# A change to a kernel

A Trainium2 kernel in raw Bass. Each change is traced through the code before it is run; then its result is given, and at the end why.

## The inputs

The reference program's inputs, by name, type and shape:

~~~text
L0_attn_inp: float32 [4, 2048, 512]
L0_attn_W_in: float32 [512, 2048]
L0_attn_conv_w: float32 [4, 1, 1024]
L0_attn_conv_b: float32 [1024]
L0_attn_W_x: float32 [1024, 32]
L0_attn_W_dt: float32 [1024, 1024]
L0_attn_b_dt: float32 [1024]
L0_attn_W_out: float32 [1024, 512]
L0_attn_A: float32 [1024, 16]
L0_attn_D: float32 [1024]
L0_ffn_W_r: float32 [512, 512]
L0_ffn_W_k: float32 [512, 512]
L0_ffn_W_v: float32 [512, 512]
L0_ffn_mu_r: float32 [512]
L0_ffn_mu_k: float32 [512]
~~~

## The kernel

This version passes the check below. Parts that the changes do not touch are left out, as marked.

~~~python
from contextlib import ExitStack
import concourse.bass as bass
from concourse import mybir
F32 = mybir.dt.float32
F32R = mybir.dt.float32r
ALU = mybir.AluOpType
ACT = mybir.ActivationFunctionType
P = 128
BATCH, SEQ, DM = 4, 2048, 512
DI, DS, KC = 1024, 16, 4
EPS = 1e-5
NB = DM // P
ND = DI // P
PAD_L, PAD_R = 1, 2
FT = 512
FJ = FT // P
FC = SEQ // FT
NX = FC
T = 256
TJ = T // P
TH = T + PAD_L + PAD_R
MC = SEQ // T
SG = 4
SD = 2
NG = DS // SG
NU = NG * ND
NC = 4
NH = 8
NM = 4
NL = 4
NA = 3
NP = 3
ROW = SEQ + PAD_L + PAD_R
def ffn_phase(nc, name, x_in, w_r, w_k, w_v, mu_r, mu_k, out, ahead, hT_pad=None):
# ... lines 35 to 37 left out
    with ExitStack() as ctx:
        def sb(n, shape, dt=F32):
            return ctx.enter_context(nc.sbuf_tensor(f"{name}_{n}", shape, dt))
        def sem(n):
            return ctx.enter_context(nc.semaphore(f"{name}_{n}"))
        ident = sb("ident", [P, P])
# ... lines 44 to 75 left out
        ps_kr = [ctx.enter_context(nc.psum_tensor(f"{name}_ps_kr{n}", [P, 512], F32)) for n in range(2)]
        ps_v = [ctx.enter_context(nc.psum_tensor(f"{name}_ps_v{n}", [P, 512], F32)) for n in range(FJ)]
        ps_t = [ctx.enter_context(nc.psum_tensor(f"{name}_ps_t{n}", [P, 512], F32)) for n in range(2)]
# ... lines 79 to 125 left out
        W_ORDER = (1, 0, 2)
        def groups(nth, of=range(NB)):
            return [(NB * nth + o, W_ORDER[nth], o) for o in of]
        def over_chunks(eng, prologue, body):
            if prologue:
                prologue()
            with eng.Fori(0, BATCH - 1) as b:
                for c in range(FC):
                    body(b, c, FC * b + c, 0)
            for c in range(FC):
                body(BATCH - 1, c, FC * (BATCH - 1) + c, FC - c)
        def norms_before_2(i, left):
            return 2 * i + 3 - {1: 2, 2: 1}.get(left, 0)
# ... lines 139 to 199 left out
            def power(which, k):
                pool.wait_ge(s_ve, k + 1)
                nc.gpsimd.tensor_tensor(rstd[:, which], ve[:, which], half[:, :], ALU.pow).then_inc(s_rs, 1)
            def shift(i, slot):
                pool.wait_ge(s_tc, NB * (i + 1))
                pool.wait_ge(s_prev, i + 1)
                pool.wait_ge(s_xr, i)
                nc.gpsimd.tensor_tensor(dsh[:, :, :], xhT[:, slot, :, 1:FT + 1], xhT[:, slot, :, 0:FT],
                                        ALU.subtract).then_inc(s_dsh, 1)
            def first_shift():
                pool.wait_ge(s_prev, 1)
                for f in range(NB):
                    pool.wait_ge(s_tc, f + 1)
                    nc.gpsimd.tensor_tensor(dsh[:, f, :], xhT[:, 0, f, 1:FT + 1], xhT[:, 0, f, 0:FT],
                                            ALU.subtract).then_inc(s_dsh0, 1)
            def prologue():
                power(0, 0)
                first_shift()
                power(0, 1)
                shift(1, 1)
                power(0, 2)
            def body(b, c, i, left):
                if left == 0 or left > 2:
                    shift(i + 2, c % 2)
                if mixer:
                    power(1, norms_before_2(i, left))
                if left == 0 or left > 3:
                    power(0, norms_before_2(i, left) + 1 if mixer else i + 3)
            over_chunks(pool, prologue, body)
        @block.scalar
        def _(act):
            def copy_weights(nth, of=range(NB)):
                for g, n, o in groups(nth, of):
                    act.wait_ge(s_wt, g + 1)
                    nc.scalar.activation(w_hi[:, n, o, :], ps_t[o % 2][:, :], ACT.Copy).then_inc(s_wh, 1)
            def first_high_xk():
                for f in range(NB):
                    act.wait_ge(s_mk, f + 1)
                    nc.scalar.activation(xk_hi[:, f, :], mix[:, f, :], ACT.Copy).then_inc(s_hi0, 1)
            def copy_xhT(i, slot, seq_start):
                if not (isinstance(i, int) and i < 2):
                    act.wait_ge(s_xr, i - 1)
                if seq_start:
                    nc.scalar.activation(xhT[:, slot, :, 0], ident[:, 0:NB], ACT.Copy, scale=0.0).then_inc(s_prev, 1)
                else:
                    act.wait_ge(s_tc, NB * i)
                    nc.scalar.activation(xhT[:, slot, :, 0], xhT[:, 1 - slot, :, FT], ACT.Copy).then_inc(s_prev, 1)
                for f in range(NB):
                    act.wait_ge(s_t, NB * i + f + 1)
                    nc.scalar.activation(xhT[:, slot, f, 1:FT + 1], ps_t[f % 2][:, :], ACT.Copy).then_inc(s_tc, 1)
            def high_xk(i):
                if not (isinstance(i, int) and i == 0):
                    act.wait_ge(s_kr, 2 * NB * i - NB)
                act.wait_ge(s_mk, NB * (i + 1))
                nc.scalar.activation(xk_hi[:, :, :], mix[:, :, :], ACT.Copy).then_inc(s_hi, 1)
            def high_xr(i):
                if not (isinstance(i, int) and i == 0):
                    act.wait_ge(s_kr, 2 * NB * i)
                act.wait_ge(s_mr, NB * (i + 1))
                nc.scalar.activation(xr_hi[:, :, :], mix[:, :, :], ACT.Copy).then_inc(s_hi, 1)
            def copy_k(i, tiles=range(NB)):
                for d in tiles:
                    act.wait_ge(s_kr, 2 * NB * i + d + 1)
                    nc.scalar.activation(ka[:, d, :], ps_kr[d % 2][:, :], ACT.Relu).then_inc(s_kre, 1)
                    act.wait_ge(s_kre, 2 * NB * i + d + 1)
                    nc.scalar.activation(ka[:, d, :], ka[:, d, :], ACT.Square).then_inc(s_sq, 1)
                    act.wait_ge(s_sq, NB * i + d + 1)
                    nc.scalar.activation(ka_hi[:, d, :], ka[:, d, :], ACT.Copy).then_inc(s_relu, 1)
            def copy_r(i, tiles):
                if not (isinstance(i, int) and i == 0):
                    act.wait_ge(s_x1, FJ * i)
                for j in tiles:
                    act.wait_ge(s_kr, 2 * NB * i + NB + j + 1)
                    nc.scalar.activation(rt[:, j, :], ps_kr[j % 2][:, :], ACT.Tanh, scale=0.5).then_inc(s_kre, 1)
            def second_norm(i, c):
                act.wait_ge(s_nb, i + 1)
                for j in range(FJ):
                    nc.scalar.activation(h2[:, j, :], x[c][:, j, :], ACT.Identity, bias=shift2[:, j:j + 1],
                                         scale=rstd[:, 1, j:j + 1]).then_inc(s_h2, 1)
            def add_second_norm(i, c):
                for j in range(FJ):
                    ins = nc.scalar.activation(x[c][:, j, :], x[c][:, j, :], ACT.Identity, bias=shift2[:, j:j + 1],
                                               scale=gain2[:, j:j + 1])
                ins.then_inc(s_xs, 1)
            def copy_h2T(i, blocks):
                for f in blocks:
                    act.wait_ge(s_t2, NB * i + f + 1)
                    nc.scalar.activation(h2T[:, f, 0:FT], ps_t[f % 2][:, :], ACT.Copy).then_inc(s_t2c, 1)
            def prologue():
                act.wait_ge(s_id, 3)
                copy_weights(0)
                copy_xhT(0, 0, True)
                first_high_xk()
                copy_weights(1, range(2))
                high_xr(0)
                copy_k(0, range(2))
                copy_weights(1, range(2, NB))
                copy_k(0, range(2, NB))
                copy_weights(2)
                copy_xhT(1, 1, False)
                high_xk(1)
                copy_r(0, range(FJ))
                high_xr(1)
# ... lines 303 to 328 left out
        def _(dve):
            V = nc.vector
            def moments(src, j):
                V.bn_stats(out=stats[:, j, :], in_=src[:, j, :]).then_inc(s_st, 1)
            def statistics(which, k):
                st = 2 * FJ * k
                dve.wait_ge(s_st, st + FJ)
                V.memset(mark[:, :], 0.0)
                for j in range(FJ):
                    V.bn_aggr(out=mv[:, which, j, :], in_=stats[:, j, :]).then_inc(s_st, 1)
                dve.wait_ge(s_st, st + 2 * FJ)
                V.tensor_scalar(ve[:, which], mv[:, which, :, 1], EPS, None, ALU.add).then_inc(s_ve, 1)
                dve.wait_ge(s_rs, k + 1)
            def norm(which, src, dst, k, done, before):
                for j in range(FJ):
                    moments(src, j)
                statistics(which, k)
                before()
                for j in range(FJ):
                    V.tensor_scalar(dst[:, j, :], src[:, j, :], mv[:, which, j, 0:1], rstd[:, which, j:j + 1],
                                    ALU.subtract, ALU.mult).then_inc(done, 1)
            def norm1(i, slot, k, nth):
                dve.wait_ge(s_x[slot], 16 * nth)
                def free():
                    if not (isinstance(i, int) and i == 0):
                        dve.wait_ge(s_t, NB * i)
                norm(0, x[slot], hx, k, s_hx, free)
            def mixed(i, slot, n, lo, hi, done, low):
# ... lines 357 to 364 left out
                for f in range(NB):
                    V.scalar_tensor_tensor(out=mix[:, f, :], in0=dsh[:, f, :], scalar=mu[:, n, f:f + 1],
                                           in1=xhT[:, slot, f, 0:FT], op0=ALU.mult, op1=ALU.add).then_inc(done, 1)
                dve.wait_ge(s_hi, 2 * i + 1 - n)
                V.tensor_tensor(lo[:, :, :], mix[:, :, :], hi[:, :, :].bitcast(F32), ALU.subtract).then_inc(low, 1)
            def mixed_k(i, slot):
                mixed(i, slot, 1, xk_lo, xk_hi, s_mk, s_xk)
            def mixed_r(i, slot):
                mixed(i, slot, 0, xr_lo, xr_hi, s_mr, s_xr)
            def split_k(i):
                for d in range(NB):
                    dve.wait_ge(s_relu, NB * i + d + 1)
                    V.tensor_tensor(ka_lo[:, d, :], ka[:, d, :], ka_hi[:, d, :].bitcast(F32),
                                    ALU.subtract).then_inc(s_ka, 1)
            def centre(half):
                for c in range(2 * half, 2 * half + 2):
                    dve.wait_ge(s_mean, c + 1)
                    for f in range(NB):
                        w = ahead.w_in[:, f, 512 * c:512 * (c + 1)]
                        ins = V.tensor_tensor(w, w, ps_kr[c % 2][:, :], ALU.subtract)
                    ins.then_inc(s_cen, 1)
            def split_weights(nth, of=range(NB)):
                for g, n, o in groups(nth, of):
                    dve.wait_ge(s_wh, g + 1)
                    V.tensor_tensor(w_lo[:, n, o, :], ps_t[o % 2][:, :], w_hi[:, n, o, :].bitcast(F32),
                                    ALU.subtract).then_inc(s_wc, 1)
            def first_mixed_k():
                dve.wait_ge(s_mu, 2 * 16)
                for f in range(NB):
                    dve.wait_ge(s_dsh0, f + 1)
                    V.scalar_tensor_tensor(out=mix[:, f, :], in0=dsh[:, f, :], scalar=mu[:, 1, f:f + 1],
                                           in1=xhT[:, 0, f, 0:FT], op0=ALU.mult, op1=ALU.add).then_inc(s_mk, 1)
                for f in range(NB):
                    dve.wait_ge(s_hi0, f + 1)
                    ins = V.tensor_tensor(xk_lo[:, f, :], mix[:, f, :], xk_hi[:, f, :].bitcast(F32), ALU.subtract)
                ins.then_inc(s_xk, 1)
# ... lines 401 to 412 left out
            def body(b, c, i, left):
                if mixer and left == 1:
                    centre(0)
                for j in range(FJ):
                    dve.wait_ge(s_v, FJ * i + j + 1)
                    dve.wait_ge(s_kre, 2 * NB * i + NB + j + 1)
                    V.scalar_tensor_tensor(out=rt[:, j, :], in0=rt[:, j, :], scalar=1.0, in1=ps_v[j][:, :],
                                           op0=ALU.add, op1=ALU.mult).then_inc(s_vt, 1)
                    dve.wait_ge(s_vt, FJ * i + j + 1)
                    V.scalar_tensor_tensor(out=x[c][:, j, :], in0=rt[:, j, :], scalar=0.25, in1=x[c][:, j, :],
                                           op0=ALU.mult, op1=ALU.add).then_inc(s_x1, 1)
                    if mixer:
                        dve.wait_ge(s_x1, FJ * i + j + 1)
                        moments(x[c], j)
                if mixer:
# ... lines 428 to 430 left out
                    V.scalar_tensor_tensor(out=shift2[:, :], in0=mv[:, 1, :, 0], scalar=-1.0, in1=rstd[:, 1],
                                           op0=ALU.mult, op1=ALU.mult)
                    V.tensor_scalar(gain2[:, :], rstd[:, 1], 1.0, None, ALU.add).then_inc(s_nb, 1)
                if mixer and left == 1:
                    centre(1)
# ... lines 436 to 446 left out
        def _(pe):
            M = nc.tensor
            def turn_weights(nth, of=range(NB)):
                for g, n, c in groups(nth, of):
                    if c == 0:
                        pe.wait_ge(s_w[n], 16)
                    if c >= 2 or nth == 2:
                        pe.wait_ge(s_wc, g - 1)
                    elif nth == 1:
                        pe.wait_ge(s_tc, NB - 1 + c)
                    for o in range(NB):
                        ins = M.transpose(ps_t[c % 2][:, o * P:(o + 1) * P],
                                          w_nat[n][:, o, c * P:(c + 1) * P], ident[:, :])
                    ins.then_inc(s_wt, 1)
            def turn(i, src, ready, done, copied_before, blocks=range(NB)):
                pe.wait_ge(ready, FJ * (i + 1))
                for f in blocks:
                    copied_before(f)
                    for j in range(FJ):
                        ins = M.transpose(ps_t[f % 2][:, j * P:(j + 1) * P], src[:, j, f * P:(f + 1) * P], ident[:, :])
                    ins.then_inc(done, 1)
            def turn1(i):
                def bank(f):
                    if f >= 2:
                        pe.wait_ge(s_tc, NB * i + f - 1)
                    elif isinstance(i, int) and i < 2:
                        pe.wait_ge(s_wc, (2 * i + 1) * NB - 1 + f)
                    elif mixer and not (isinstance(i, int) and i < 3):
                        pe.wait_ge(s_t2c, NB * (i - 2))
                    else:
                        pe.wait_ge(s_tc, NB * i)
                turn(i, hx, s_hx, s_t, bank)
            def turn2(i, blocks=range(NB)):
                def bank(f):
                    if f >= 2:
                        pe.wait_ge(s_t2c, NB * i + f - 1)
                    elif isinstance(i, int) and i >= BATCH * FC - 2:
                        pe.wait_ge(s_tc, NB * BATCH * FC)
                        if i == BATCH * FC - 1:
                            pe.wait_ge(s_t2c, NB * i)
                    else:
                        pe.wait_ge(s_tc, NB * (i + 3))
                turn(i, h2, s_h2, s_t2, bank, blocks)
            def bank_free(n, first):
                if not (first and n < 2):
                    pe.wait_ge(s_kre, n - 1)
            def split_product(ps, terms):
                last = len(terms) - 1
                for n, (a_hi, a_lo, b_hi, b_lo) in enumerate(terms):
                    M.matmul(ps, a_hi, b_lo, start=(n == 0), stop=False)
                    M.matmul(ps, a_hi, b_hi, start=False, stop=False)
                    ins = M.matmul(ps, a_lo, b_hi, start=False, stop=(n == last))
                return ins
            def k_products(i, tiles=range(NB)):
                pe.wait_ge(s_xk, i + 1)
                for d in tiles:
                    bank_free(2 * NB * i + d, isinstance(i, int) and i == 0 and d < 2)
                    o = slice(d * P, (d + 1) * P)
                    ins = split_product(ps_kr[d % 2][:, :], [
                        (w_hi[:, 1, f, o], w_lo[:, 1, f, o], xk_hi[:, f, :], xk_lo[:, f, :]) for f in range(NB)])
                    ins.then_inc(s_kr, 1)
            def r_products(i, tiles=range(FJ)):
                pe.wait_ge(s_xr, i + 1)
                for j in tiles:
                    bank_free(2 * NB * i + NB + j, False)
                    t = slice(j * P, (j + 1) * P)
                    ins = split_product(ps_kr[j % 2][:, :], [
                        (xr_hi[:, f, t], xr_lo[:, f, t], w_hi[:, 0, f, :], w_lo[:, 0, f, :]) for f in range(NB)])
                    ins.then_inc(s_kr, 1)
            def v_products(i, c):
                pe.wait_ge(s_ka, NB * (i + 1))
                if c == 0:
                    pe.wait_ge(s_xk, i + 2)
                else:
                    pe.wait_ge(s_vt, FJ * i)
                for j in range(FJ):
                    t = slice(j * P, (j + 1) * P)
                    ins = split_product(ps_v[j][:, :], [
                        (ka_hi[:, d, t], ka_lo[:, d, t], w_hi[:, 2, d, :], w_lo[:, 2, d, :]) for d in range(NB)])
                    ins.then_inc(s_v, 1)
            def prologue():
                pe.wait_ge(s_id, 3)
                turn_weights(0)
                turn1(0)
                turn_weights(1, range(2))
                k_products(0, range(2))
                turn_weights(1, range(2, NB))
                k_products(0, range(2, NB))
                turn_weights(2)
                turn1(1)
                r_products(0)
            def w_in_means(half):
                for c in range(2 * half, 2 * half + 2):
                    if half:
                        pe.wait_ge(s_cen, c - 1)
                    for f in range(NB):
                        ins = M.matmul(ps_kr[c % 2][:, :], mean_w[:, :], ahead.w_in[:, f, 512 * c:512 * (c + 1)],
                                       start=(f == 0), stop=(f == NB - 1))
                    ins.then_inc(s_mean, 1)
# ... lines 546 to 566 left out
def bcast(ap, n):
    return ap.unsqueeze(1).to_broadcast([ap.shape[0], n, ap.shape[1]])
def mixer_phase(nc, hT_pad, xs_in, ahead, w_dt, w_out, w_k, mu_r, mu_k, bc_dram, out):
    xs_v = xs_in.rearrange("b (c j p) d -> (b c) p j d", c=MC, p=P)
    out_v = out.rearrange("b (c j p) d -> (b c) p j d", c=MC, p=P)
    LAST = BATCH * MC - 1
    with ExitStack() as ctx:
        def sb(n, shape):
            return ctx.enter_context(nc.sbuf_tensor(f"mx_{n}", shape, F32))
        def sem(n):
            return ctx.enter_context(nc.semaphore(f"mx_{n}"))
        ident = sb("ident", [P, P])
# ... lines 579 to 581 left out
        cw, cb, bdt, d_sb, a_sb = ahead.cw, ahead.cb, ahead.bdt, ahead.d, ahead.a
# ... lines 583 to 593 left out
        hc = sb("hc", [P, NC, SD, T])
        hp = sb("hp", [P, NH, SG - SD, T])
        xo = sb("xo", [P, TJ, DM])
        ps_y = [ctx.enter_context(nc.psum_tensor(f"mx_ps_y{n}", [P, 512], F32)) for n in range(2)]
        ps_da = [ctx.enter_context(nc.psum_tensor(f"mx_ps_da{n}", [P, SD, T], F32)) for n in range(NA)]
        ps_m = [ctx.enter_context(nc.psum_tensor(f"mx_ps_m{n}", [P, 512], F32)) for n in range(NP)]
# ... lines 600 to 612 left out
        s_u = sem("u_ready")
# ... lines 614 to 622 left out
        s_du = sem("du_ready")
        s_m1 = sem("dbu_ready")
        s_da = sem("da_ready")
        s_sc = sem("scanned")
        s_kd = sem("psum_state_kept")
        s_st = sem("sbuf_state_kept")
        s_m2 = sem("psum_states_times_c")
        s_pr = sem("sbuf_states_times_c")
        s_rc = sem("psum_states_summed")
        s_r = sem("sbuf_states_summed")
        s_zc = sem("z_copied")
        s_zs = sem("z_silu")
        s_yd = sem("yd_ready")
        s_ya = sem("last_state_added")
        s_g = sem("gated")
        s_x = sem("xs_loaded")
        s_o = sem("out_ready")
        s_out = ahead.s_x2
        s_rst = sem("state_zeroed")
        block = ctx.enter_context(nc.Block())
        IN_AT = [NG * b - NU - 9 for b in range(ND)]
        GATE_AT = [NG * b - 11 for b in range(ND)]
        BC_AT = [-10]
        DU_AT = [NG * b - 1 for b in range(ND)]
        DT_AT = [NG * b - 8 for b in range(ND)]
        U_SILU_AT = [2 * NG * k - NU - 3 for k in range(ND // 2)]
        Z_SILU_AT = [2 * NG * k - 3 for k in range(ND // 2)]
        YG_AT = [NG * b + NG + 5 for b in range(ND)]
        OUT_AT = [NU - 6, NU - 2, NU + 2, NU + 7, NU + 11, NU + 14, NU + 15, NU + 18]
        OUT_PARTS = len(OUT_AT) // TJ
        LAST_OUT_AT = [24, 26]
        EVAC_AT = [NU + 9, NU + 20]
        TAPS, ZCOPY, COPY = 1, 1, 2
        RELU, EXP, LOG, ADD = 2, 2, 3, 5
        KEEP_LAG, SUMC_LAG, SUM_LAG = 1, 3, 4
        TIMES = list(range(0, NU - NG, 2)) + list(range(NU - NG, NU))
        TIMES_AT = [n + 4 if n < NU - NG else n + 3 for n in TIMES]
        EARLIEST = IN_AT[0]
        DA_BANK = [p % NA for p in range(2 * NU - 1)] + [1]
        def is0(i):
            return isinstance(i, int) and i == 0
        def due(units, n, i, lag=0):
            shifts = [s for s in (2, 1, 0, -1) if not isinstance(i, int) or 0 <= i + s <= LAST]
            return [(b, s) for s in shifts for b, at in enumerate(units) if at + lag == n - NU * s]
        def due_before(units, n, lag=0):
            return [(b, c) for c in (1, 0) for b, at in enumerate(units) if at + lag + NU * c == n]
        def due_after(units, n, lag=0):
            return [b for b, at in enumerate(units) if at + lag == NU + n]
        def m_bank(b):
            return ps_m[b % 2]
        def in_bank(b):
            return ps_m[(b + 1) % 2]
        ps_c = ps_m[2]
        def over_chunks(eng, prologue, body, sequence=None, epilogue=None):
            if prologue:
                prologue()
            if sequence:
                sequence(0)
# ... lines 681 to 694 left out
        def _(sp):
            def load_hT(b, c, par):
                sp.dma_start(hT[par][:, :, :], hT_pad[:, :, bass.ds(ROW * b + T * c, TH)]).then_inc(s_ht[par], 16)
            def spread(g, dst, done, first):
                rows = bc_dram[first + SG * g:first + SG * (g + 1), :].rearrange("s t -> (s t)")
                sp.dma_start(dst[:, g].rearrange("p s t -> p (s t)"),
                             rows.unsqueeze(0).to_broadcast([P, SG * T])).then_inc(done[g], 16)
            def store_bc(i):
                sp.wait_ge(s_bc, 16 * (i + 1))
                sp.dma_start(bc_dram[:, :], bc[:, :]).then_inc(s_bcd, 16)
            def store_out(i):
                sp.wait_ge(s_o, TJ * (i + 1))
                sp.dma_start(out_v[i], xo[:, :, :]).then_inc(s_out, 16)
# ... lines 708 to 737 left out
            def last_pair(b):
                for par in range(2):
                    chunk(MC * b + MC - 2 + par, par, b + 1, par)
# ... lines 741 to 751 left out
            for c in range(MC - 1):
                chunk(MC * (BATCH - 1) + c, c % 2, BATCH - 1, c + 2)
            sp.wait_ge(s_pz, ND * (LAST + 1))
            sp.dma_start(ahead.tokens(0), out.rearrange("b (c j p) d -> (b c) p j d", c=FC, p=P)[0]).then_inc(ahead.s_x0, 16)
            sp.dma_start(ahead.tokens(1), w_k.rearrange("(o p) c -> p o c", p=P)).then_inc(ahead.s_wk, 16)
            for n, m in enumerate((mu_r, mu_k)):
                sp.dma_start(ahead.mu[:, n, :], m.rearrange("(o p) -> p o", p=P),
                             allow_slow_non_contiguous=True).then_inc(ahead.s_mu, 16)
            store_out(LAST - 1)
            sp.wait_ge(s_out, 16 * LAST)
            sp.dma_start(xo[:, :, :], xs_v[LAST]).then_inc(s_x, 16)
            store_out(LAST)
        @block.gpsimd
        def _(pool):
            G = nc.gpsimd
            G.memset(ident[:, :], 0.0).then_inc(s_id, 1)
            pool.wait_ge(s_id, 1)
            G.affine_select(out=ident[:, :], in_=ident[:, :], compare_op=ALU.not_equal, fill=1.0,
                            base=0, pattern=[[-1, P]], channel_multiplier=1).then_inc(s_id, 1)
            def add_log(c, b):
                d = dl[:, b % NL, :]
                pool.wait_ge(s_sp, ND * c + (b + 1))
                G.tensor_tensor(d, d, en[:, b % 2, :], ALU.add).then_inc(s_dl, 1)
            def times_c(c, n):
                b, g = divmod(n, NG)
                k = 1 if b == ND - 1 else 2
                if b == 0:
                    for m in range(k):
                        pool.wait_ge(s_cl[g + m], 16 * (c + 1))
                h = hp[:, n % NH:n % NH + k, :, :]
                pool.wait_ge(s_st, NU * c + (n + k))
                G.tensor_tensor(h, h, cs[:, g:g + k, SD:SG, :], ALU.mult).then_inc(s_pr, k)
            def delta_u(c, cp, b):
                pool.wait_ge(s_dl, ND * c + b + 1)
                G.tensor_tensor(du[:, b % 2, :], dl[:, b % NL, :], u[:, cp, b, :], ALU.mult).then_inc(s_du, 1)
            def prologue():
                for n in range(EARLIEST, 0):
                    for b, c in due_before(DT_AT, n, ADD):
                        add_log(c, b)
                    for b, c in due_before(DU_AT, n):
                        delta_u(c, c, b)
            def body(i, par):
                for n in range(NU):
# ... lines 795 to 797 left out
                    if g == 0:
                        pool.wait_ge(s_du, ND * i + b + 1)
                    if not (is0(i) and n < NM):
                        pool.wait_ge(s_sc, 2 * NU * i + 2 * (n - NM + 1))
                    G.tensor_tensor(dbu[:, n % NM], bs[:, g], bcast(du[:, b % 2, :], SG), ALU.mult).then_inc(s_m1, 1)
                    for m, s in due(TIMES_AT, n, i):
                        times_c(i + s, TIMES[m])
# ... lines 805 to 808 left out
            def epilogue():
                for n in range(NU):
                    for m in due_after(TIMES_AT, n):
                        times_c(LAST, TIMES[m])
            over_chunks(pool, prologue, body, None, epilogue)
        @block.scalar
        def _(act):
            A = nc.scalar
            def first_tap(c, cp, b):
                act.wait_ge(s_pi, ND * c + (b + 1))
                if not (isinstance(c, int) and c < 2):
                    act.wait_ge(s_yd, ND * (c - 2) + (b + 1))
                A.activation(u[:, cp, b, :], in_bank(b)[:, 0:T], ACT.Identity, bias=cb[:, b:b + 1],
                             scale=cw[:, 0, b:b + 1]).then_inc(s_c0, 1)
            def silu_u(c, cp, k):
                q = u[:, cp, 2 * k:2 * k + 2, :]
                act.wait_ge(s_cq, ND * c + (2 * k + 2))
                A.activation(q, q, ACT.Silu).then_inc(s_u, 2)
            def copy_z(c, cp, b):
                act.wait_ge(s_pz, ND * c + (b + 1))
                if b == 0 and not (isinstance(c, int) and c < 2):
                    act.wait_ge(s_po, TJ * (c - 1))
                A.activation(gy[:, cp, b, :], m_bank(b)[:, 0:T], ACT.Copy).then_inc(s_zc, 1)
            def silu_z(c, cp, k):
                q = gy[:, cp, 2 * k:2 * k + 2, :]
                act.wait_ge(s_zc, ND * c + (2 * k + 2))
                A.activation(q, q, ACT.Silu).then_inc(s_zs, 2)
            def copy_bc(c):
                act.wait_ge(s_pb, c + 1)
                if not is0(c):
                    act.wait_ge(s_bcd, 16 * c)
                A.activation(bc[:, :], ps_c[0:2 * DS, 0:T], ACT.Copy).then_inc(s_bc, 16)
            def relu(c, b):
                act.wait_ge(s_pd, ND * c + (b + 1))
                if not (is0(c) and b < 2):
                    act.wait_ge(s_dl, ND * c + (b - 1))
                A.activation(en[:, b % 2, :], m_bank(b)[:, 0:T], ACT.Abs, bias=bdt[:, b:b + 1]).then_inc(s_abs, 1)
                A.activation(dl[:, b % NL, :], m_bank(b)[:, 0:T], ACT.Relu, bias=bdt[:, b:b + 1]).then_inc(s_rl, 1)
            def exp_neg(c, b):
                act.wait_ge(s_abs, ND * c + (b + 1))
                A.activation(en[:, b % 2, :], en[:, b % 2, :], ACT.Exp, scale=-1.0).then_inc(s_en, 1)
            def log(c, b):
                act.wait_ge(s_en, ND * c + (b + 1))
                A.activation(en[:, b % 2, :], en[:, b % 2, :], ACT.Ln, bias=1.0).then_inc(s_sp, 1)
            def keep(c, n):
                b, g = divmod(n, NG)
                act.wait_ge(s_sc, 2 * (NU * c + n + 1))
                A.activation(hst[:, b, SG * g + SD:SG * (g + 1)], hp[:, n % NH, :, T - 1], ACT.Copy).then_inc(s_st, 1)
            def before(p):
                return max(q for q in range(p - 2 * NU, p) if DA_BANK[q % (2 * NU)] == DA_BANK[p])
            def bank_scanned(i, p):
                if not is0(i) or before(p) >= 0:
                    act.wait_ge(s_sc, 2 * NU * i + (before(p) + 1))
            def keep_psum(i, p):
                m = before(p) // 2
                if is0(i) and m < 0:
                    return
                b, g = divmod(m % NU, NG)
                act.wait_ge(s_m2, NU * i + (m + 1))
                A.activation(hst[:, b, SG * g:SG * g + SD], ps_da[DA_BANK[p]][:, :, T - 1], ACT.Copy).then_inc(s_kd, 1)
            def psum_kept(i, p):
                m = before(p) // 2
                if not is0(i) or m >= 0:
                    act.wait_ge(s_kd, NU * i + (m + 1))
            def prologue():
                act.wait_ge(s_wv, 16 * 6)
                A.preload_act_table_set("silu_and_others")
                for n in range(EARLIEST, 0):
                    for b, c in due_before(IN_AT, n, TAPS):
                        first_tap(c, c, b)
                    if n == DT_AT[0] + RELU:
                        A.preload_act_table_set("natural_log_exp_and_others")
                    for b, c in due_before(DT_AT, n, RELU):
                        relu(c, b)
                    for b, c in due_before(GATE_AT, n, ZCOPY):
                        copy_z(c, c, b)
                    for b, c in due_before(BC_AT, n, COPY):
                        copy_bc(c)
                    for b, c in due_before(DT_AT, n, EXP):
                        exp_neg(c, b)
                    for b, c in due_before(DT_AT, n, LOG):
                        log(c, b)
                    if due_before(Z_SILU_AT, n):
                        A.preload_act_table_set("silu_and_others")
                    for k, c in due_before(U_SILU_AT, n):
                        silu_u(c, c, k)
                    for k, c in due_before(Z_SILU_AT, n):
                        silu_z(c, c, k)
                    if due_before(Z_SILU_AT, n):
                        A.preload_act_table_set("natural_log_exp_and_others")
            def body(i, par):
                for n in range(NU):
# ... lines 901 to 911 left out
                        for k in range(SD):
                            s = SG * g + SD * half + k
                            ins = A.activation(ps_da[DA_BANK[p]][:, k, :], dl[:, b % NL, :], ACT.Exp, scale=a_sb[:, b, s:s + 1])
                        ins.then_inc(s_da, 1)
                        if half == 0:
                            for bb, s in due(DT_AT, n, i, RELU):
                                relu(i + s, bb)
                            for bb, s in due(IN_AT, n, i, TAPS):
                                first_tap(i + s, (par + s) % 2, bb)
                    if n >= KEEP_LAG:
                        keep(i, n - KEEP_LAG)
                    elif not is0(i):
                        keep(i - 1, NU + n - KEEP_LAG)
                    for bb, s in due(GATE_AT, n, i, ZCOPY):
                        copy_z(i + s, (par + s) % 2, bb)
                    for bb, s in due(BC_AT, n, i, COPY):
                        copy_bc(i + s)
                    for bb, s in due(DT_AT, n, i, EXP):
                        exp_neg(i + s, bb)
                    for bb, s in due(DT_AT, n, i, LOG):
                        log(i + s, bb)
                    if due(Z_SILU_AT, n, i):
                        A.preload_act_table_set("silu_and_others")
                        for k, s in due(Z_SILU_AT, n, i):
                            silu_z(i + s, (par + s) % 2, k)
                        for k, s in due(U_SILU_AT, n, i):
                            silu_u(i + s, (par + s) % 2, k)
                        A.preload_act_table_set("natural_log_exp_and_others")
            def epilogue():
                for n in range(NU):
                    if n < KEEP_LAG:
                        keep(LAST, NU + n - KEEP_LAG)
            over_chunks(act, prologue, body, None, epilogue)
        @block.vector
        def _(dve):
            V = nc.vector
            def weights():
                dve.wait_ge(s_wv, 16 * 6)
            def conv(c, cp, b, step):
                q = u[:, cp, b, :]
                if step == 1:
                    dve.wait_ge(s_c0, ND * c + (b + 1))
                else:
                    dve.wait_ge(s_cv, (KC - 2) * ND * c + ((KC - 2) * b + step - 1))
                V.scalar_tensor_tensor(out=q, in0=in_bank(b)[:, step:step + T], scalar=cw[:, step, b:b + 1],
                                       in1=q, op0=ALU.mult, op1=ALU.add).then_inc(s_cq if step == KC - 1 else s_cv, 1)
            def with_skip(c, cp, b):
                dve.wait_ge(s_r, NU * c + NG * (b + 1))
                V.scalar_tensor_tensor(out=ps_y[b % 2][:, 0:T], in0=u[:, cp, b, :], scalar=d_sb[:, b:b + 1],
                                       in1=ps_y[b % 2][:, 0:T], op0=ALU.mult, op1=ALU.add).then_inc(s_yd, 1)
            def add_last_state(c, b):
                y = ps_y[b % 2][:, 0:T]
                dve.wait_ge(s_yd, ND * c + (b + 1))
                V.tensor_tensor(y, y, hp[:, (NG * (b + 1) - 1) % NH, SG - SD - 1, :], ALU.add).then_inc(s_ya, 1)
            def gated(c, cp, b):
                q = gy[:, cp, b, :]
                dve.wait_ge(s_zs, ND * c + (b + 1))
                dve.wait_ge(s_ya, ND * c + (b + 1))
                V.tensor_tensor(q, ps_y[b % 2][:, 0:T], q, ALU.mult).then_inc(s_g, 1)
            def residual(c, j):
                dve.wait_ge(s_po, TJ * c + (j + 1))
                dve.wait_ge(s_x, 16 * (c + 1))
                ps = ps_m[j] if isinstance(c, int) and c == LAST else ps_c
                V.tensor_tensor(xo[:, j, :], ps[:, :], xo[:, j, :], ALU.add).then_inc(s_o, 1)
            def scan(i, n, half, k):
                b, g = divmod(n, NG)
                p = 2 * n + half
                if k == 0:
                    dve.wait_ge(s_da, 2 * NU * i + (p + 1))
                s = SD * half + k
                da = ps_da[DA_BANK[p]][:, k, :]
                ins = V.tensor_tensor_scan(da if half == 0 else hp[:, n % NH, k, :], da, dbu[:, n % NM, s, :],
                                           hst[:, b, SG * g + s:SG * g + s + 1], ALU.mult, ALU.add)
                if k == SD - 1:
                    ins.then_inc(s_sc, 1)
            def times_c(i, n):
                b, g = divmod(n, NG)
                dve.wait_ge(s_sc, 2 * NU * i + (2 * n + 1))
                if b == 0:
                    dve.wait_ge(s_cl[g], 16 * (i + 1))
                if not (is0(i) and n < NC):
                    dve.wait_ge(s_rc, NU * i + (n - NC + 1))
                V.tensor_tensor(hc[:, n % NC, :, :], ps_da[DA_BANK[2 * n]][:, :, :], cs[:, g, 0:SD, :],
                                ALU.mult).then_inc(s_m2, 1)
            def prologue():
                weights()
                for n in range(EARLIEST, 0):
                    for b, c in due_before(IN_AT, n, TAPS):
                        for step in range(1, KC):
                            conv(c, c, b, step)
            seq = {}
            def sequence(b):
                if not is0(b):
                    dve.wait_ge(s_st, NU * MC * b)
                    dve.wait_ge(s_kd, NU * MC * b)
                V.memset(hst[:, :, :], 0.0).then_inc(s_rst, 1)
                seq["now"] = b
            def finish(i, par, n):
                for b, s in due(YG_AT, n, i):
                    add_last_state(i + s, b)
                for j, s in due(EVAC_AT, n, i):
                    residual(i + s, j)
                for b, s in due(YG_AT, n, i):
                    gated(i + s, (par + s) % 2, b)
            def taps(i, par, n, step):
                for b, s in due(IN_AT, n, i, TAPS):
                    conv(i + s, (par + s) % 2, b, step)
            def body(i, par):
                for n in range(NU):
# ... lines 1021 to 1026 left out
                        if n == NU - 2:
                            dve.wait_ge(s_kd, NU * i)
                    dve.wait_ge(s_m1, NU * i + (n + 1))
                    if not (is0(i) and n < NH):
                        dve.wait_ge(s_r, NU * i + (n - NH + 1))
                    scan(i, n, 0, 0)
                    scan(i, n, 0, 1)
                    scan(i, n, 1, 0)
                    times_c(i, n)
                    for b, s in due(YG_AT, n, i):
                        with_skip(i + s, (par + s) % 2, b)
                    scan(i, n, 1, 1)
                    taps(i, par, n, 1)
                    taps(i, par, n, 2)
                    finish(i, par, n)
                    taps(i, par, n, 3)
            def epilogue():
                for n in range(NU):
                    for b in due_after(YG_AT, n):
                        with_skip(LAST, LAST % 2, b)
                        add_last_state(LAST, b)
                        gated(LAST, LAST % 2, b)
                for j in range(TJ):
                    residual(LAST, j)
            over_chunks(dve, prologue, body, sequence, epilogue)
        @block.tensor
        def _(pe):
            M = nc.tensor
            def input_product(c, cp, b):
                if is0(c):
                    if b >= 2:
                        pe.wait_ge(s_cq, b - 1)
                elif not (isinstance(c, int) and c == 1 and b == 0):
                    pe.wait_ge(s_rl, ND * (c - 1) + b)
                if b == 0:
                    pe.wait_ge(s_ht[cp], 8 * (c - cp) + 16)
                for f in range(NB):
                    ins = M.matmul(in_bank(b)[:, 0:TH], w_in_sb[:, f, b * P:(b + 1) * P], hT[cp][:, f, :],
                                   start=(f == 0), stop=(f == NB - 1))
                ins.then_inc(s_pi, 1)
            def gate_product(c, cp, b):
                if isinstance(c, int) and c == LAST and b > 0:
                    pe.wait_ge(s_rl, ND * c + b - 1)
                else:
                    pe.wait_ge(s_cq, ND * (c + 1) + b)
                for f in range(NB):
                    ins = M.matmul(m_bank(b)[:, 0:T], w_in_sb[:, f, DI + b * P:DI + (b + 1) * P], hT[cp][:, f, PAD_L:PAD_L + T],
                                   start=(f == 0), stop=(f == NB - 1))
                ins.then_inc(s_pz, 1)
            def bc_product(c, cp):
                if not (isinstance(c, int) and c < 2):
                    pe.wait_ge(s_o, TJ * (c - 1))
                pe.wait_ge(s_u, ND * (c + 1))
                for k in range(ND):
                    ins = M.matmul(ps_c[0:2 * DS, 0:T], w_x_sb[:, k, :], u[:, cp, k, :],
                                   start=(k == 0), stop=(k == ND - 1))
                ins.then_inc(s_pb, 1)
            def dt_product(c, cp, b):
                pe.wait_ge(s_zc, ND * c + (b + 1))
                pe.wait_ge(s_u, ND * (c + 1))
                for k in range(ND):
                    ins = M.matmul(m_bank(b)[:, 0:T], w_dt_sb[:, k, b * P:(b + 1) * P], u[:, cp, k, :],
                                   start=(k == 0), stop=(k == ND - 1))
                ins.then_inc(s_pd, 1)
            def out_product(c, cp, j, bs):
                if bs[0] == 0 and j == 0:
                    pe.wait_ge(s_bc, 16 * (c + 2))
                elif bs[0] == 0:
                    pe.wait_ge(s_o, TJ * c + j)
                pe.wait_ge(s_g, ND * c + (bs[-1] + 1))
                for b in bs:
                    ins = M.matmul(ps_c[:, :], gy[:, cp, b, j * P:(j + 1) * P], w_out_sb[:, b, :],
                                   start=(b == 0), stop=(b == ND - 1), skip_group_check=True)
                if bs[-1] == ND - 1:
                    ins.then_inc(s_po, 1)
            def last_out_product(j, bs):
                if bs[0] == 0:
                    pe.wait_ge(s_rl, ND * (LAST + 1))
                pe.wait_ge(s_g, ND * LAST + (bs[-1] + 1))
                for b in bs:
                    ins = M.matmul(ps_m[j][:, :], gy[:, LAST % 2, b, j * P:(j + 1) * P], w_out_sb[:, b, :],
                                   start=(b == 0), stop=(b == ND - 1), skip_group_check=True)
                if bs[-1] == ND - 1:
                    ins.then_inc(s_po, 1)
            def sum_psum_states(c, n):
                b, g = divmod(n, NG)
                if g == 0 and (b >= 2 or not is0(c)):
                    pe.wait_ge(s_g, ND * c + (b - 1))
                pe.wait_ge(s_m2, NU * c + (n + 1))
                for k in range(SD):
                    ins = M.matmul(ps_y[b % 2][:, 0:T], ident[:, :], hc[:, n % NC, k, :],
                                   start=(g == 0 and k == 0), stop=False, skip_group_check=True)
                ins.then_inc(s_rc, 1)
            def sum_states(c, n):
                b, g = divmod(n, NG)
                pe.wait_ge(s_pr, NU * c + (n + 1))
                last = 1 if g == NG - 1 else 0
                for k in range(SG - SD - last):
                    ins = M.matmul(ps_y[b % 2][:, 0:T], ident[:, :], hp[:, n % NH, k, :],
                                   start=False, stop=(g == NG - 1), skip_group_check=True)
                ins.then_inc(s_r, 1)
            def prologue():
                for n in range(EARLIEST, 0):
                    for b, c in due_before(DT_AT, n):
                        pe.wait_ge(s_wdt, 16)
                        dt_product(c, c, b)
                    for b, c in due_before(GATE_AT, n):
                        gate_product(c, c, b)
                    for b, c in due_before(IN_AT, n):
                        input_product(c, c, b)
                    for b, c in due_before(BC_AT, n):
                        pe.wait_ge(s_wv, 16 * 6)
                        bc_product(c, c)
                pe.wait_ge(s_id, 2)
                pe.wait_ge(s_wo, 16)
# ... lines 1142 to 1168 left out
            def epilogue():
                for n in range(SUM_LAG):
                    if n == 2:
                        for j in range(TJ):
                            last_out_product(j, range(4, 6))
                    if n == 3:
                        for j in range(TJ):
                            last_out_product(j, range(6, 7))
                    sum_states(LAST, NU + n - SUM_LAG)
                    if n < SUMC_LAG:
                        sum_psum_states(LAST, NU + n - SUMC_LAG)
                for j in range(TJ):
                    last_out_product(j, range(7, 8))
            over_chunks(pe, prologue, body, None, epilogue)
class Ahead:
    def __init__(self, nc, ctx, w_in, conv_w, conv_b, w_x, b_dt, d_vec, a_mat):
        def sb(n, shape):
            return ctx.enter_context(nc.sbuf_tensor(f"mx_{n}", shape, F32))
        def sem(n):
            return ctx.enter_context(nc.semaphore(f"mx_{n}"))
# ... lines 1189 to 1214 left out
    def tokens(self, n):
        return self.w_in[:, n, :].rearrange("p (j d) -> p j d", j=FJ)
    def channels(self, n):
        return self.w_in[:, n, :].rearrange("p (f t) -> p f t", f=NB)
def program(nc, inp, w_in, conv_w, conv_b, w_x, w_dt, b_dt, w_out, a_mat, d_vec, w_r, w_k, w_v, mu_r, mu_k, out):
    xs = nc.dram_tensor("xs_scratch", (BATCH, SEQ, DM), F32).ap()
    x2 = nc.dram_tensor("x2_scratch", (BATCH, SEQ, DM), F32).ap()
    hT_pad = nc.dram_tensor("hT_scratch", (P, NB, BATCH * ROW), F32).ap()
    bc_dram = nc.dram_tensor("bc_scratch", (2 * DS, T), F32).ap()
    with ExitStack() as ctx:
        ahead = Ahead(nc, ctx, w_in, conv_w, conv_b, w_x, b_dt, d_vec, a_mat)
        ffn_phase(nc, "f1", inp, w_r, w_k, w_v, mu_r, mu_k, xs, ahead, hT_pad)
        mixer_phase(nc, hT_pad, xs, ahead, w_dt, w_out, w_k, mu_r, mu_k, bc_dram, x2)
        ffn_phase(nc, "f2", x2, w_r, w_k, w_v, mu_r, mu_k, out, ahead)
_INS = ["L0_attn_inp", "L0_attn_W_in", "L0_attn_conv_w", "L0_attn_conv_b", "L0_attn_W_x", "L0_attn_W_dt",
        "L0_attn_b_dt", "L0_attn_W_out", "L0_attn_A", "L0_attn_D", "L0_ffn_W_r", "L0_ffn_W_k", "L0_ffn_W_v",
        "L0_ffn_mu_r", "L0_ffn_mu_k"]
def kernel(**inputs):
# ... lines 1233 to 1237 left out
    for name in _INS:
        a = np.ascontiguousarray(inputs[name])
        arrays[f"in_{name}"] = a
        args.append(nc.dram_tensor(f"in_{name}", a.shape, mybir.dt.from_np(a.dtype), kind="ExternalInput").ap())
    args.append(nc.dram_tensor("out_dram", (BATCH, SEQ, DM), F32, kind="ExternalOutput").ap())
# ... lines 1243 to 1246 left out
~~~

## The check

Each version is built for the chip and then run in the instruction-level simulator with its race detector on. The run must end, and the outputs must be finite and agree with the reference within bounds. A version can fail by a data race, a semaphore race, a deadlock, NaN or inf, wrong values, a read of memory that it has not written, or a refusal by the build. The simulator fills memory that was never written with NaN and refuses most reads of bytes that still belong to an earlier tile.

## Change 1, to the kernel above

~~~diff
--- before.py
+++ after.py
@@ -632,8 +632,8 @@
         s_r = sem("sbuf_states_summed")
         s_zc = sem("z_copied")
         s_zs = sem("z_silu")
-        s_yd = sem("yd_ready")
-        s_ya = sem("last_state_added")
+        s_yd = sem("skip_in_psum")
+        s_ya = sem("last_states_added")
         s_g = sem("gated")
         s_x = sem("xs_loaded")
         s_o = sem("out_ready")
@@ -647,6 +647,7 @@
         DT_AT = [NG * b - 8 for b in range(ND)]
         U_SILU_AT = [2 * NG * k - NU - 3 for k in range(ND // 2)]
         Z_SILU_AT = [2 * NG * k - 3 for k in range(ND // 2)]
+        SKIP_AT = [NG * b + NG - 1 for b in range(ND)]
         YG_AT = [NG * b + NG + 5 for b in range(ND)]
         OUT_AT = [NU - 6, NU - 2, NU + 2, NU + 7, NU + 11, NU + 14, NU + 15, NU + 18]
         OUT_PARTS = len(OUT_AT) // TJ
@@ -668,6 +669,8 @@
             return [(b, c) for c in (1, 0) for b, at in enumerate(units) if at + lag + NU * c == n]
         def due_after(units, n, lag=0):
             return [b for b, at in enumerate(units) if at + lag == NU + n]
+        def y_sum(b):
+            return ps_y[b % 2][:, 0:T]
         def m_bank(b):
             return ps_m[b % 2]
         def in_bank(b):
@@ -817,13 +820,18 @@
             def first_tap(c, cp, b):
                 act.wait_ge(s_pi, ND * c + (b + 1))
                 if not (isinstance(c, int) and c < 2):
-                    act.wait_ge(s_yd, ND * (c - 2) + (b + 1))
+                    act.wait_ge(s_du, ND * (c - 2) + (b + 1))
                 A.activation(u[:, cp, b, :], in_bank(b)[:, 0:T], ACT.Identity, bias=cb[:, b:b + 1],
                              scale=cw[:, 0, b:b + 1]).then_inc(s_c0, 1)
             def silu_u(c, cp, k):
                 q = u[:, cp, 2 * k:2 * k + 2, :]
                 act.wait_ge(s_cq, ND * c + (2 * k + 2))
                 A.activation(q, q, ACT.Silu).then_inc(s_u, 2)
+            def skip(c, cp, b):
+                act.wait_ge(s_u, ND * c + 2 * (b // 2) + 2)
+                if not (is0(c) and b < 2):
+                    act.wait_ge(s_g, ND * c + (b - 1))
+                A.activation(y_sum(b), u[:, cp, b, :], ACT.Copy, scale=d_sb[:, b:b + 1]).then_inc(s_yd, 1)
             def copy_z(c, cp, b):
                 act.wait_ge(s_pz, ND * c + (b + 1))
                 if b == 0 and not (isinstance(c, int) and c < 2):
@@ -918,6 +926,8 @@
                                 relu(i + s, bb)
                             for bb, s in due(IN_AT, n, i, TAPS):
                                 first_tap(i + s, (par + s) % 2, bb)
+                            for bb, s in due(SKIP_AT, n, i):
+                                skip(i + s, (par + s) % 2, bb)
                     if n >= KEEP_LAG:
                         keep(i, n - KEEP_LAG)
                     elif not is0(i):
@@ -955,19 +965,16 @@
                     dve.wait_ge(s_cv, (KC - 2) * ND * c + ((KC - 2) * b + step - 1))
                 V.scalar_tensor_tensor(out=q, in0=in_bank(b)[:, step:step + T], scalar=cw[:, step, b:b + 1],
                                        in1=q, op0=ALU.mult, op1=ALU.add).then_inc(s_cq if step == KC - 1 else s_cv, 1)
-            def with_skip(c, cp, b):
+            def add_last_states(c, b):
+                y = y_sum(b)
                 dve.wait_ge(s_r, NU * c + NG * (b + 1))
-                V.scalar_tensor_tensor(out=ps_y[b % 2][:, 0:T], in0=u[:, cp, b, :], scalar=d_sb[:, b:b + 1],
-                                       in1=ps_y[b % 2][:, 0:T], op0=ALU.mult, op1=ALU.add).then_inc(s_yd, 1)
-            def add_last_state(c, b):
-                y = ps_y[b % 2][:, 0:T]
-                dve.wait_ge(s_yd, ND * c + (b + 1))
-                V.tensor_tensor(y, y, hp[:, (NG * (b + 1) - 1) % NH, SG - SD - 1, :], ALU.add).then_inc(s_ya, 1)
+                for n in (NG * b + NG - 2, NG * b + NG - 1):
+                    V.tensor_tensor(y, y, hp[:, n % NH, SG - SD - 1, :], ALU.add).then_inc(s_ya, 1)
+                    dve.wait_ge(s_ya, 2 * (ND * c + b) + n % 2 + 1)
             def gated(c, cp, b):
                 q = gy[:, cp, b, :]
                 dve.wait_ge(s_zs, ND * c + (b + 1))
-                dve.wait_ge(s_ya, ND * c + (b + 1))
-                V.tensor_tensor(q, ps_y[b % 2][:, 0:T], q, ALU.mult).then_inc(s_g, 1)
+                V.tensor_tensor(q, y_sum(b), q, ALU.mult).then_inc(s_g, 1)
             def residual(c, j):
                 dve.wait_ge(s_po, TJ * c + (j + 1))
                 dve.wait_ge(s_x, 16 * (c + 1))
@@ -1008,7 +1015,7 @@
                 seq["now"] = b
             def finish(i, par, n):
                 for b, s in due(YG_AT, n, i):
-                    add_last_state(i + s, b)
+                    add_last_states(i + s, b)
                 for j, s in due(EVAC_AT, n, i):
                     residual(i + s, j)
                 for b, s in due(YG_AT, n, i):
@@ -1033,8 +1040,6 @@
                     scan(i, n, 0, 1)
                     scan(i, n, 1, 0)
                     times_c(i, n)
-                    for b, s in due(YG_AT, n, i):
-                        with_skip(i + s, (par + s) % 2, b)
                     scan(i, n, 1, 1)
                     taps(i, par, n, 1)
                     taps(i, par, n, 2)
@@ -1043,8 +1048,7 @@
             def epilogue():
                 for n in range(NU):
                     for b in due_after(YG_AT, n):
-                        with_skip(LAST, LAST % 2, b)
-                        add_last_state(LAST, b)
+                        add_last_states(LAST, b)
                         gated(LAST, LAST % 2, b)
                 for j in range(TJ):
                     residual(LAST, j)
@@ -1110,19 +1114,19 @@
                     ins.then_inc(s_po, 1)
             def sum_psum_states(c, n):
                 b, g = divmod(n, NG)
-                if g == 0 and (b >= 2 or not is0(c)):
-                    pe.wait_ge(s_g, ND * c + (b - 1))
+                if g == 0:
+                    pe.wait_ge(s_yd, ND * c + (b + 1))
                 pe.wait_ge(s_m2, NU * c + (n + 1))
                 for k in range(SD):
-                    ins = M.matmul(ps_y[b % 2][:, 0:T], ident[:, :], hc[:, n % NC, k, :],
-                                   start=(g == 0 and k == 0), stop=False, skip_group_check=True)
+                    ins = M.matmul(y_sum(b), ident[:, :], hc[:, n % NC, k, :],
+                                   start=False, stop=False, skip_group_check=True)
                 ins.then_inc(s_rc, 1)
             def sum_states(c, n):
                 b, g = divmod(n, NG)
                 pe.wait_ge(s_pr, NU * c + (n + 1))
-                last = 1 if g == NG - 1 else 0
+                last = 1 if g >= NG - 2 else 0
                 for k in range(SG - SD - last):
-                    ins = M.matmul(ps_y[b % 2][:, 0:T], ident[:, :], hp[:, n % NH, k, :],
+                    ins = M.matmul(y_sum(b), ident[:, :], hp[:, n % NH, k, :],
                                    start=False, stop=(g == NG - 1), skip_group_check=True)
                 ins.then_inc(s_r, 1)
             def prologue():
~~~

### Trace

1. The hunks in order.
- Semaphore names: `s_yd` and `s_ya` are renamed.
- `SKIP_AT = NG*b+NG-1` is added, and `y_sum(b)` names `ps_y[b % 2][:, 0:T]`.
- `first_tap` waits on `s_du` in place of `s_yd` before it overwrites `u[:, cp, b]`.
- `skip` on ScalarE writes `d*u` into the `ps_y` bank after `s_u` and `s_g`, and increments `s_yd`. It is called in `body` under `half == 0`.
- `with_skip` leaves VectorE. `add_last_states` adds two `hp` tiles and counts `s_ya` twice per block. `gated` loses its `s_ya` wait.
- `sum_psum_states` waits on `s_yd` in place of `s_g`, and every matmul has `start=False`.
- `sum_states` leaves out k=1 for g=2 as well as g=3.

2. Schedule of `skip`. NG=4, ND=8, NU=32, so SKIP_AT is 3, 7, ..., 31. `due` gives a match only with s=0, since every value lies in 0..31. Each chunk therefore issues its eight skips in its own body, and no prologue or epilogue call is missing. The 32 chunks give `s_yd` 256 increments, all from ScalarE and in block order.

3. Does `skip` overwrite a bank still in use? The wait is `s_g >= ND*c+b-1`. For c=0, b=2 it is 1, which is `gated(0,0)`. For c=1, b=0 it is 7, which is `gated(0,6)`, the last user of bank 0. For c=1, b=1 it is 8, which is `gated(0,7)`. For c=31, b=7 it is 254, which is `gated(31,5)`. `gated` follows the two adds on VectorE, and those follow `s_r`, so all matmuls on the bank have completed. Blocks 0 and 1 of chunk 0 find banks with no earlier user in this phase. No PSUM conflict arises here.

4. Does PE start before the seed? `sum_psum_states` at g=0 waits `s_yd >= ND*c+b+1`, exactly the increment of `skip(c, b)`. The removed `s_g` wait survives through `skip`, whose threshold is the same ND*c+b-1. The order is transitive for b>=2 or c>0.

5. With no `start=True`, does the first matmul add or overwrite? The Trainium skill's PSUM page says that a matmul without first_mm adds where the written-bit is set and overwrites where it is clear, and that ScalarE writes do not alter the bits. Its safe seed is only 0 unless the bits are known to be set, so the state must be found. In this program `ffn_phase` "f1" runs first with 2+4+2 = 8 PSUM tensors of [P,512] F32, each one full bank, thus all eight banks.
- `k_products`, `r_products` and `v_products` write all 512 columns on 128 partitions in `ps_kr` and `ps_v`. Four fp32 transposes of 128 columns fill each `ps_t` bank.
- A group's start clears a bank's bits, but the same matmul then sets all 512 columns. For `ps_t`, a later transpose with a clearing flag could leave only its own 128 columns set.

6. That last point needs the bank address. `ps_kr` is declared first among the printed PSUM tensors of f1, and `ps_y` first among those of the mixer. Equal order and equal size place `ps_y` on the banks of `ps_kr`, if the released addresses are reused in that order. The last writers there are full-width products or `w_in_means`, whose outputs are `ps_kr[c % 2][:, :]`. All bits of columns 0:256 are set. Within the mixer nothing starts a group in `ps_y` any more, so no bit is cleared. The first matmul adds to `d*u` in chunk 0 and in every later chunk. The suspicion closes on `ps_kr[c % 2][:, :]` and on the removal of the only start in that bank.

7. Is the old data of the earlier tensor read? `skip` writes exactly 0:T, and the matmuls, adds and `gated` use only 0:T. Every byte is written under the new name first. `skip_group_check=True` stands on the matmuls that lack a start.

8. Operands of `skip`: input in SBUF fp32, output in PSUM fp32, and a [P,1] scale. The ScalarE page allows per-partition pointer scale and PSUM operands, and Copy is filler in every table set. `d_sb` was used by VectorE after `s_wv` 96; ScalarE's prologue has the same wait. `u` is read after `s_u >= 8c+2(b//2)+2`, the count reached by the `silu_u` of that pair.

9. Is `u` overwritten early? `first_tap(c+2, b)` falls at 4b+24 relative to chunk c, while `skip(c, b)` is at 4b+3, earlier on ScalarE. Pool's read is covered by `s_du`. `dt_product(c, 7)` reads every block of u: `input_product(c+2, 0)` waits `s_rl >= 8(c+1)`, which means all relus, hence all dt products, of chunk c are done, and `first_tap` waits for `s_pi`. Completion of `skip` is carried by the s_yd, PE, s_r, s_g chain. No reader is left uncovered.

10. `s_ya` count. For c=0, b=0, n=2 waits 1 and n=3 waits 2. For b=1, n=6 waits 3 and n=7 waits 4. For c=31, b=7 the values are 511 and 512. The second add reads y after the first completes, and `gated` follows the second wait, so removal of its own wait is harmless.

11. Are the `hp` tiles live? For b=0 the adds read slots 2 and 3 at step 9, after `s_r >= 4`, which carries `s_pr` for both. Slot 2 is next scanned at step 10 and slot 3 at step 11, after `finish` of step 9 on the same engine. For b=7 the reads are at step 5 of the next chunk, with slots 6 and 7 rewritten at 6 and 7. PE sums k=0 only at g=2,3, and VectorE adds k=1 once for each, so no term is lost or doubled.

12. Can the new waits close a cycle? ScalarE at step 4b+3 waits for `gated(b-2)`, at VectorE step 4b+1. That needs `s_r` from PE step 4b-1, Pool's times at 4b-2 and `keep` at ScalarE step 4b-4, all earlier. PE at 4b+3 waits for that skip; VectorE needs the resulting `s_rc` at 4b+4. `first_tap` at 4b+4 needs PE's input product of 4b+3, which skip does not need. At the end, skip(31,7) at step 31 waits for the gate of b=5 at step 29. Exact lead of the exponentials lies partly in lines of `body` left out; the printed waits show no cycle.

13. Weighing. No fault was found. The riskiest access is the `start=False` matmul on the ScalarE seed, closed by the full-width matmuls on `ps_kr` that leave the bits set; next is the write of `skip`, closed by `act.wait_ge(s_g, ND * c + (b - 1))`. The residual doubt is the inherited bits. The forecast is that the version passes.

Verdict before the run: it passes the check (chance of passing: 82 in 100).

### Result

The version passed the check.

## Why change 1 passed

A near version failed with a data race:

~~~text
PsumBankConflict: PSUM bank conflict (core 0): Activation WRITE(mx_ps_y0) and the earlier PE WRITE(mx_ps_y0) both use PSUM bank 0, partitions 0-31, and nothing orders them: the earlier instruction is PE instruction #3006 and engine Activation is only synchronized with PE instructions through #2998.
Prior Instruction I-37773 :  PE Matmult wait:S[mx_sbuf_states_times_c]>=4 out=[dt.float32@mx_ps_y0_set:[[512, 128], [1, 256]]] in=[dt.float32@mx_hp_set+1536:[[4096, 128], [1, 256]], dt.float32@mx_ident_set:[[128, 128], [1, 128]]] start_tensor_calc=False stop_tensor_calc=True tile_size=(128, 128) tile_position=(0, 0)  update:S[mx_sbuf_states_summed]++1
[cut]
~~~

From that version to this one:

~~~diff
--- before.py
+++ after.py
@@ -648,5 +648,5 @@
         U_SILU_AT = [2 * NG * k - NU - 3 for k in range(ND // 2)]
         Z_SILU_AT = [2 * NG * k - 3 for k in range(ND // 2)]
-        SKIP_AT = [NG * b - 1 for b in range(ND)]
+        SKIP_AT = [NG * b + NG - 1 for b in range(ND)]
         YG_AT = [NG * b + NG + 5 for b in range(ND)]
         OUT_AT = [NU - 6, NU - 2, NU + 2, NU + 7, NU + 11, NU + 14, NU + 15, NU + 18]
@@ -671,5 +671,5 @@
             return [b for b, at in enumerate(units) if at + lag == NU + n]
         def y_sum(b):
-            return ps_y[b % 2][:, T * (b // 2 % 2):T * (b // 2 % 2 + 1)]
+            return ps_y[b % 2][:, 0:T]
         def m_bank(b):
             return ps_m[b % 2]
@@ -830,6 +830,6 @@
             def skip(c, cp, b):
                 act.wait_ge(s_u, ND * c + 2 * (b // 2) + 2)
-                if not (is0(c) and b < 4):
-                    act.wait_ge(s_g, ND * c + (b - 3))
+                if not (is0(c) and b < 2):
+                    act.wait_ge(s_g, ND * c + (b - 1))
                 A.activation(y_sum(b), u[:, cp, b, :], ACT.Copy, scale=d_sb[:, b:b + 1]).then_inc(s_yd, 1)
             def copy_z(c, cp, b):
@@ -897,6 +897,4 @@
                     for b, c in due_before(DT_AT, n, LOG):
                         log(c, b)
-                    for b, c in due_before(SKIP_AT, n):
-                        skip(c, c, b)
                     if due_before(Z_SILU_AT, n):
                         A.preload_act_table_set("silu_and_others")
@@ -929,4 +927,6 @@
                             for bb, s in due(IN_AT, n, i, TAPS):
                                 first_tap(i + s, (par + s) % 2, bb)
+                            for bb, s in due(SKIP_AT, n, i):
+                                skip(i + s, (par + s) % 2, bb)
                     if n >= KEEP_LAG:
                         keep(i, n - KEEP_LAG)
@@ -941,6 +941,4 @@
                     for bb, s in due(DT_AT, n, i, LOG):
                         log(i + s, bb)
-                    for bb, s in due(SKIP_AT, n, i):
-                        skip(i + s, (par + s) % 2, bb)
                     if due(Z_SILU_AT, n, i):
                         A.preload_act_table_set("silu_and_others")
~~~

The easiest place to break is `skip`: ScalarE now writes the `ps_y` bank that PE accumulates into. `act.wait_ge(s_g, ND * c + (b - 1))` holds it until `gated(c, b - 2)`. That follows both adds, and those follow `dve.wait_ge(s_r, NU * c + NG * (b + 1))`, so every matmul of the bank's earlier block is complete. PE then waits `s_yd` for the seed.

The near version put alternate blocks in separate column halves and waited only for `b - 3`, with no such wait for `b < 4` in chunk 0. The message names PE's `sum_states` matmul on `mx_ps_y0`: its wait for 4 on `s_pr` fits n=3, block 0. The Activation write is not identified; it is likely `skip(0, 2)`, in the other half of that bank. Activation was ordered with PE only through #2998, and the matmul is #3006. The message gives the rule: unordered access to one bank and partitions conflicts. The PSUM page agrees for disjoint columns too.

The other risk is a seed under `start=False`. By the PSUM page, matmuls add only where bits are set, and no start in `ps_y` remains to clear them. The pass agrees with the bits being set; the chip was not run.

The trace in hindsight. The forecast was right. Step 3 decided it: the thresholds 1, 7, 8 and 254 recount correctly and each names the gate that ends the bank's earlier use. Steps 4 and 10 to 12 recount as well. Step 6 rested on a guess, that `ps_y` lands on the banks of `ps_kr`, "if the released addresses are reused in that order". The message puts `mx_ps_y0` in bank 0; the bank of `ps_kr` is not printed. The pass agrees, for the simulator, with the seed being added to rather than overwritten. Step 12 left part of `body` open; the run's end settles that no deadlock arises.

To carry over. When another engine is made to seed a PSUM accumulator, check that its write waits for the last access to the whole bank in the 32-partition quadrants it writes, since separate columns do not separate the accesses. Check also that the written-bits are set before the first matmul without a start.
